# A change to a kernel

A Trainium2 kernel in raw Bass. Each change is traced through the code before it is run; then its result is given, and at the end why.

## The inputs

The reference program's inputs, by name, type and shape:

~~~text
x: float32 [16, 100, 512]
ctx_1024: float32 [16, 722, 512]
mask_BxSxS2_ff0: float32 [16, 100, 722]
g_xattn: float32 [1]
g_ffn: float32 [1]
L0_xattn_Wq: float32 [512, 512]
L0_xattn_bq: float32 [512]
L0_xattn_Wk: float32 [512, 512]
L0_xattn_bk: float32 [512]
L0_xattn_Wv: float32 [512, 512]
L0_xattn_bv: float32 [512]
L0_xattn_Wo: float32 [512, 512]
L0_xattn_bo: float32 [512]
L0_ffn_w1: float32 [8, 512, 1024]
L0_ffn_b1: float32 [8, 1024]
L0_ffn_w2: float32 [8, 1024, 1024]
L0_ffn_b2: float32 [8, 1024]
L0_ffn_w3: float32 [8, 1024, 512]
L0_ffn_b3: float32 [8, 512]
L0_ffn_gate_w: float32 [512, 8]
L0_ffn_gate_b: float32 [8]
~~~

## The kernel

This version passes the check below. Parts that the changes do not touch are left out, as marked.

~~~python
from contextlib import ExitStack
import numpy as np
import concourse.bass as bass
from concourse import mybir
F32 = mybir.dt.float32
F32R = mybir.dt.float32r
I32 = mybir.dt.int32
U32 = mybir.dt.uint32
ALU = mybir.AluOpType
ACT = mybir.ActivationFunctionType
AX = mybir.AxisListType
P = 128
B, S, D = 16, 100, 512
T = 722
H, HD = 16, 32
DT = D // P
# ... lines 17 to 19 left out
TT = 121
TP = NT * TT
HALF = T // 2
EVEN = HALF + HALF % 2
HALVES = [(0, EVEN), (EVEN, EVEN)]
SCALE = float(HD) ** -0.5
EPS = 1e-5
# ... lines 27 to 45 stand in the diff
EARLIER, IN_ALL = 64, 128
def build(nc, x, ctx_in, mask, g_x, g_f, wq, bq, wk, bk, wv, bv, wo, bo,
          w1, b1, w2, b2, w3, b3, gw, gb, out):
    xs_dram = nc.dram_tensor("expert_in_rows", [ROWS, ROW], F32, kind="Internal").ap()
    top = ExitStack()
    with top:
        def sb(stack, name, shape, dt=F32):
            return stack.enter_context(nc.sbuf_tensor(name, shape, dt))
        def sem(name):
            return top.enter_context(nc.semaphore(name))
        bank_rows = top.enter_context(nc.psum_tensor("bank_rows", [P, 8, 512], F32))
# ... lines 57 to 74 stand in the diff
    bk_loaded = sem("bk_loaded")
    small_loaded = sem("small_loaded")
# ... lines 77 to 81 left out
    ident_step = sem("ident_step")
    pads_zero = sem("pads_zero")
# ... lines 84 to 89 stand in the diff
    xln_loaded = sem("xln_loaded")
    xres_loaded = sem("xres_loaded")
# ... lines 92 to 126 left out
    y_ready = sem("y_ready")
# ... lines 128 to 140 left out
    mem = ExitStack()
    with mem:
        wq_sb = sb(mem, "wq_sb", [P, DT, D])
        wo_sb = sb(mem, "wo_sb", [P, DT, D])
        wk_hl = [sb(mem, f"wk_{n}", [P, DT, D], F32R) for n in ("high", "low")]
        wv_hl = [sb(mem, f"wv_{n}", [P, DT, D], F32R) for n in ("high", "low")]
# ... lines 147 to 157 left out
        ctx_t = [sb(mem, f"ctx_t_{n}", [P, DT, TP], F32R) for n in ("high", "low")]
        k_t = sb(mem, "k_t", [P, DT, 2, 2 * EVEN], F32R)
        v_sb = sb(mem, "v_sb", [TT, NT, H, 2, HD], F32R)
        q_pad = [sb(mem, f"q_pad_{n}", [P, DT, HQ, S], F32R) for n in ("high", "low")]
# ... lines 162 to 181 left out
        before = sb(mem, "before", [S, S])
# ... lines 183 to 185 left out
        next_row = sb(mem, "next_row", [P, E])
# ... lines 187 to 196 left out
        either = sb(mem, "either", [S, E])
        row_of = sb(mem, "row_of", [S, E])
# ... lines 199 to 216 stand in the diff
            pads = (ctx_sb[96:TT, NT - 1, :], eps[:], q_pad[0][:].bitcast(F32), q_pad[1][:].bitcast(F32),
                    probs[:, :, T:TP])
            for k, (pad, value) in enumerate(zip(pads, (0.0, EPS, 0.0, 0.0, 0.0))):
                nc.gpsimd.memset(pad, value).then_inc(pads_zero, 1)
                pool.wait_ge(pads_zero, k + 1)
            nc.gpsimd.memset(ident[:], 0.0).then_inc(ident_step, 1)
            pool.wait_ge(ident_step, 1)
            nc.gpsimd.affine_select(out=ident[:], in_=ident[:], compare_op=ALU.not_equal, fill=1.0,
                                    base=0, pattern=[[-1, P]], channel_multiplier=1).then_inc(ident_step, 1)
            nc.gpsimd.memset(filling[:], 0.0).then_inc(fill_step, 1)
            pool.wait_ge(fill_step, 1)
            for t in range(TPB):
                nc.gpsimd.iota(filling[:, t, D:D + 1].bitcast(I32), [[0, 1]], base=B * S + t * P,
                               channel_multiplier=1).then_inc(fill_step, 1)
                pool.wait_ge(fill_step, t + 2)
# ... lines 232 to 240 stand in the diff
            for dst, value in ((before, 0.0), (ones, 1.0), (up_to, 1.0)):
                nc.gpsimd.memset(dst[:], value).then_inc(route_consts, 1)
                made += 1
                pool.wait_ge(route_consts, made)
            nc.gpsimd.affine_select(out=before[:], in_=before[:], compare_op=ALU.is_ge, fill=1.0,
                                    base=0, pattern=[[-1, S]], channel_multiplier=1).then_inc(route_consts, 1)
            made += 1
            pool.wait_ge(route_consts, made)
# ... lines 249 to 254 stand in the diff
                pool.sem_inc(scatter_go, 1)
                for k in range(2):
                    nc.gpsimd.indirect_dma_start(
                        out=xs_dram, out_offset=bass.IndirectOffsetOnAxis(ap=pair_row[:, k:k + 1], axis=0),
                        in_=x2[:, k, :], in_offset=None).then_inc(rows_scattered, 16)
            with pool.Fori(0, B) as b:
                scatter(b)
            pool.wait_ge(rows_scattered, 32 * B)
        @block.sync
        def _(sp):
            def load_ctx(n):
                src = batch_rows(ctx_in, n)
                for i in range(NT):
                    rows = min(TT, T - i * TT)
                    sp.dma_start(ctx_sb[0:rows, i, :], src[i * TT:i * TT + rows, :]).then_inc(ctx_loaded, 16)
# ... lines 270 to 630 left out
        def _(dve):
# ... lines 632 to 775 left out
            def make_table():
                done = [0]
                def then(ins):
                    done[0] += 1
                    ins.then_inc(table_step, 1)
# ... lines 781 to 801 stand in the diff
                    for i in range(0 if b is None else 4, NT):
# ... lines 803 to 848 left out
            dve.wait_ge(route_consts, ROUTE_CONSTS)
# ... lines 850 to 855 left out
CHUNKS_OF = (DT, HT, HT // 2)
EARLY = 5
AHEAD = [(0, k, 0) for k in range(CHUNKS_OF[0])] + [(1, k, 0) for k in range(EARLY)]
# ... lines 859 to 874 stand in the diff
    xs_transposed = sem("xs_transposed")
    xs_hi = sem("xs_hi")
    xs_lo = sem("xs_lo")
    h1_ready = sem("h1_ready")
# ... lines 879 to 881 left out
    h2_ready = sem("h2_ready")
# ... lines 883 to 903 stand in the diff
        xs_sb = sb(mem, "xs_sb", [P, TPB, ROW])
        next_number = sb(mem, "next_number", [P, TPB], U32)
        next_weight = sb(mem, "next_weight", [P, TPB])
# ... lines 907 to 917 stand in the diff
        def before_in_stage(i, ahead):
            if ahead:
                return AHEAD[i - STAGES] if i >= STAGES else None
            if i >= STAGES:
                return IN_BLOCK[i - STAGES]
            which, k, of_next = IN_BLOCK[i - STAGES]
            return which, k, of_next - 1
# ... lines 925 to 939 stand in the diff
                last = before_in_stage(i, ahead)
                if last is not None:
                    sp.wait_ge(chunk_lo[last[0]], CHUNKS_OF[last[0]] * (n + last[2]) + last[1] + 1)
                rows, _, kt = chunk_source(which, k)
                src = as_rows((w1, w2, w3)[which][bass.ds(e, 1), rows, :]).rearrange("(t p) n -> p t n", p=P)
# ... lines 945 to 969 stand in the diff
                if has_next:
                    e_next, row_next = expert(n + 1), first_row_of(n + 1)
                for i, (_, _, of_next) in enumerate(IN_BLOCK):
# ... lines 973 to 995 stand in the diff
                pool.sem_inc(pool_go, 1)
            def read_carried(n):
# ... lines 998 to 1000 left out
                nc.gpsimd.tensor_copy(next_number[:], xs_sb[:, :, D].bitcast(U32)).then_inc(carried_loaded, 1)
# ... lines 1002 to 1036 stand in the diff
        def _(pe):
            def transpose_rows(n):
                pe.wait_ge(xs_loaded, 16 * n + 16)
                for t in range(TPB):
                    if not (isinstance(n, int) and n == 0):
                        pe.wait_ge(xs_lo, TPB * (n - 1) + t + 1)
                    for c in range(DT):
                        last = nc.tensor.transpose(xt_bank[t][:, c * P:(c + 1) * P],
                                                   xs_sb[:, t, c * P:(c + 1) * P], ident[:])
                    last.then_inc(xs_transposed, 1)
            def hidden(n, layer):
                src, kt = hidden_input(layer)
                w = w_hl[layer]
                ready, g_done, hi_done, lo_done = layer_sems[layer]
# ... lines 1051 to 1054 left out
                for m, k in tiles:
                    if k == 0 and m >= 4:
                        pe.wait_ge(g_done, HT * n + m - 3)
                    elif k == 0 and layer == 1:
                        pe.wait_ge(h1_gelu, HT * n + m + 5)
                    if m == 0:
                        pe.wait_ge(chunk_lo[layer], CHUNKS_OF[layer] * n + k + 1)
                        if layer == 1:
                            pe.wait_ge(h1_lo, HT * n + k + 1)
                    for s, (a, c) in enumerate(PRODUCTS):
                        last = nc.tensor.matmul(mm_bank[m % 4][:, 0:BLOCK], w[a][:, k, m * P:(m + 1) * P],
                                                src[c][:, k, :], start=(k == 0 and s == 0),
                                                stop=(k == kt - 1 and s == 2))
                    if k == kt - 1:
                        last.then_inc(ready, 1)
# ... lines 1070 to 1076 stand in the diff
                            pe.wait_ge(h2_lo, HT * n + k + 1)
                        for s, (a, c) in enumerate(PRODUCTS):
                            last = nc.tensor.matmul(y_bank[t][:], h_hl[1][a][:, k, t * P:(t + 1) * P],
# ... lines 1080 to 1094 stand in the diff
            src = stage[:, place_in_ring(i, ahead)[0], :].rearrange("p (t n) -> p t n", t=kt)
            return src, w_hl[which][0][:, tiles, :], w_hl[which][1][:, tiles, :]
        def numbers(part):
            return [IN_BLOCK.index(c) for c in part]
        @block.scalar
        def _(act):
# ... lines 1101 to 1107 stand in the diff
                nc.scalar.activation(hi, src, ACT.Copy).then_inc(chunk_hi[which], 1)
            def rows_high(n):
                for t in range(TPB):
                    act.wait_ge(xs_transposed, TPB * n + t + 1)
                    src = xt_bank[t][:].rearrange("p (c s) -> p c s", c=DT)
                    nc.scalar.activation(xs_t[0][:, :, t * P:(t + 1) * P], src, ACT.Copy).then_inc(xs_hi, 1)
            def bias_of(n, layer, m):
                if isinstance(n, int):
                    return biases[:, n % 2, layer, m:m + 1]
                return biases[:, bass.ds(n % 2, 1), layer, m:m + 1].rearrange("p a b -> p (a b)")
            def gelu_tile(n, layer, m):
                ready, g_done, hi_done, lo_done = layer_sems[layer]
                act.wait_ge(ready, HT * n + m + 1)
                if m >= 2:
                    act.wait_ge(lo_done, HT * n + m - 1)
                elif layer == 1:
                    act.wait_ge(h1_lo, HT * n + HT - 1 + m)
                elif m == 0:
                    act.wait_ge(h2_lo, HT * n)
# ... lines 1127 to 1133 stand in the diff
                    if m % 2 and m // 2 < len(second_rest):
                        chunk_high(n, second_rest[m // 2])
                for m, i in enumerate(numbers(THIRD_AND_NEXT)):
                    gelu_tile(n, 1, m)
                    if m % 2 == 0 or has_next:
                        chunk_high(n, i)
                if has_next:
# ... lines 1141 to 1154 stand in the diff
                which, k, of_next = (AHEAD if ahead else IN_BLOCK)[i]
                dve.wait_ge(chunk_hi[which], CHUNKS_OF[which] * (n + of_next) + k + 1)
                src, hi, lo = chunk_places(i, ahead)
                nc.vector.tensor_tensor(lo, src, hi.bitcast(F32), ALU.subtract).then_inc(chunk_lo[which], 1)
            def rows_low(n):
                for t in range(TPB):
                    dve.wait_ge(xs_hi, TPB * n + t + 1)
                    src = xt_bank[t][:].rearrange("p (c s) -> p c s", c=DT)
                    at = slice(t * P, (t + 1) * P)
                    nc.vector.tensor_tensor(xs_t[1][:, :, at], src, xs_t[0][:, :, at].bitcast(F32),
                                            ALU.subtract).then_inc(xs_lo, 1)
            def split_tile(n, layer, m):
                ready, g_done, hi_done, lo_done = layer_sems[layer]
                hi, lo = (h_hl[layer][a][:, m, :] for a in (0, 1))
                dve.wait_ge(g_done, HT * n + m + 1)
                nc.vector.tensor_copy(hi, gelu[:, m % 2, :]).then_inc(hi_done, 1)
# ... lines 1171 to 1181 stand in the diff
                for m in range(HT):
                    split_tile(n, 0, m)
                    if m % 2 and m // 2 < len(second_rest):
                        chunk_low(n, second_rest[m // 2])
                for m, i in enumerate(numbers(THIRD_AND_NEXT)):
                    split_tile(n, 1, m)
                    if m % 2 == 0 or has_next:
                        chunk_low(n, i)
                if has_next:
                    rows_low(n + 1)
# ... lines 1192 to 1204 stand in the diff
        "L0_ffn_w3", "L0_ffn_b3", "L0_ffn_gate_w", "L0_ffn_gate_b"]
# ... lines 1206 to 1223 left out
~~~

## The check

Each version is built for the chip and then run in the instruction-level simulator with its race detector on. The run must end, and the outputs must be finite and agree with the reference within bounds. A version can fail by a data race, a semaphore race, a deadlock, NaN or inf, wrong values, a read of memory that it has not written, or a refusal by the build. The simulator fills memory that was never written with NaN and refuses most reads of bytes that still belong to an earlier tile.

## Change 1, to the kernel above

~~~diff
--- before.py
+++ after.py
@@ -27,19 +27,22 @@
 E, HID = 8, 1024
 HT = HID // P
 BLOCK = 256
-NBLOCKS = (2 * B * S + E * (BLOCK - 1)) // BLOCK
-REGION = B * S + BLOCK
+UNITS = (2 * B * S + E * (P - 1)) // P
+NSMALL = E
+NBIG = (UNITS - NSMALL) // 2
+REGION = -(-B * S // P) * P
 SPARE_ROW = E * REGION
 ROWS = SPARE_ROW + BLOCK
 ROW = D + 2
-MAXB = -(-B * S // BLOCK)
+MAXB = -(-B * S // P)
+MAXPAIRS = MAXB // 2
 TPB = BLOCK // P
 BIG = float(np.finfo(np.float32).max)
 PRODUCTS = ((0, 0), (0, 1), (1, 0))
 SCORE_BUFS = 3
 LN_STEPS = 6
 PADS = 5
-ROUTE_CONSTS = 12
+ROUTE_CONSTS = 14
 STEP_EITHER = 11
 ROUTE_STEPS = STEP_EITHER + 10
 HELD_AFTER = (5, 6)
@@ -57,18 +60,17 @@
         banks = [bank_rows[:, i, :] for i in range(8)]
         ident = sb(top, "ident", [P, P])
         filling = sb(top, "filling", [P, TPB, ROW])
-        expert_end = sb(top, "expert_end", [1, E], I32)
-        block_expert = sb(top, "block_expert", [1, NBLOCKS], I32)
-        block_row = sb(top, "block_row", [1, NBLOCKS], I32)
-        attention(nc, sb, sem, bank_rows, banks, ident, filling, expert_end, block_expert, block_row,
+        block_expert = sb(top, "block_expert", [1, NSMALL + NBIG], I32)
+        block_row = sb(top, "block_row", [1, NSMALL + NBIG], I32)
+        attention(nc, sb, sem, bank_rows, banks, ident, filling, block_expert, block_row,
                   xs_dram, x, ctx_in, mask, g_x, g_f, wq, bq, wk, bk, wv, bv, wo, bo, gw, gb, out)
-        experts(nc, sb, sem, banks, ident, filling, expert_end, block_expert, block_row,
+        experts(nc, sb, sem, banks, ident, filling, block_expert, block_row,
                 xs_dram, w1, b1, w2, b2, w3, b3, out)
 def batch_rows(a, n):
     return a[n] if isinstance(n, int) else a[bass.ds(n, 1), :, :].rearrange("a s d -> (a s) d")
 def out_rows(out, n):
     return out[n * S:(n + 1) * S, :] if isinstance(n, int) else out[bass.ds(n * S, S), :]
-def attention(nc, sb, sem, bank_rows, banks, ident, filling, expert_end, block_expert, block_row,
+def attention(nc, sb, sem, bank_rows, banks, ident, filling, block_expert, block_row,
               xs_dram, x, ctx_in, mask, g_x, g_f, wq, bq, wk, bk, wv, bv, wo, bo, gw, gb, out):
     score_bank, pt_bank, o_bank = banks[0:4], banks[4:6], banks[6:8]
     score_pair = [bank_rows[0:S, 2 * k:2 * k + 2, :] for k in range(2)]
@@ -84,6 +86,7 @@
     gates_ready = sem("gates_ready")
     fill_step = sem("fill_step")
     spare_filled = sem("spare_filled")
+    regions_filled = sem("regions_filled")
     route_consts = sem("route_consts")
     ctx_loaded = sem("ctx_loaded")
     mask_loaded = sem("mask_loaded")
@@ -199,18 +202,25 @@
         row_pick = sb(mem, "row_pick", [S, 2, E])
         row_f = sb(mem, "row_f", [S, 2])
         pair_row = sb(mem, "pair_row", [S, 2], U32)
-        block_rows_below = sb(mem, "block_rows_below", [1, E, MAXB])
-        block_id = sb(mem, "block_id", [1, NBLOCKS, E])
-        block_start = sb(mem, "block_start", [1, NBLOCKS])
+        rows_below = sb(mem, "rows_below", [1, E, MAXB])
+        pair_below = sb(mem, "pair_below", [1, E, MAXPAIRS])
+        big_id = sb(mem, "big_id", [1, NBIG, E])
+        big_start = sb(mem, "big_start", [1, NBIG])
+        small_id = sb(mem, "small_id", [1, NSMALL])
         pairs_of = sb(mem, "pairs_of", [1, E])
         over = sb(mem, "over", [1, E, MAXB])
-        blocks_of = sb(mem, "blocks_of", [1, E])
-        blocks_end = sb(mem, "blocks_end", [1, E])
+        over_pair = sb(mem, "over_pair", [1, E, MAXPAIRS])
+        units_of = sb(mem, "units_of", [1, E])
+        blocks_of = sb(mem, "blocks_of", [1, 2, E])
+        blocks_end = sb(mem, "blocks_end", [1, 2, E])
         up_to = sb(mem, "up_to", [1, E, E])
-        blocks_to = sb(mem, "blocks_to", [1, E, E])
+        blocks_to = sb(mem, "blocks_to", [1, 2, E, E])
         shift = sb(mem, "shift", [1, E])
-        ended = sb(mem, "ended", [1, 2, NBLOCKS, E])
-        table_f = sb(mem, "table_f", [1, 3, NBLOCKS])
+        ended = sb(mem, "ended", [1, 2, NBIG, E])
+        table_f = sb(mem, "table_f", [1, 3, NBIG])
+        small_f = sb(mem, "small_f", [1, 7, NSMALL])
+        small_ended = sb(mem, "small_ended", [1, 4, NSMALL, E])
+        pair_step = sb(mem, "pair_step", [1, E - 1])
         block = mem.enter_context(nc.Block())
         @block.gpsimd
         def _(pool):
@@ -232,9 +242,11 @@
             made = 0
             for dst, pattern, step in ((expert_id, [[1, E]], 0), (first_row, [[REGION, E]], 0),
                                        (next_row, [[REGION, E]], 0), (token, [[0, 1]], 1),
-                                       (block_rows_below, [[0, E], [BLOCK, MAXB]], 0),
-                                       (block_id, [[1, NBLOCKS], [0, E]], 0), (block_start, [[BLOCK, NBLOCKS]], 0)):
-                nc.gpsimd.iota(dst[:], pattern, base=0, channel_multiplier=step,
+                                       (rows_below, [[0, E], [P, MAXB]], 0),
+                                       (pair_below, [[0, E], [BLOCK, MAXPAIRS]], 0),
+                                       (big_id, [[1, NBIG], [0, E]], 0), (big_start, [[BLOCK, NBIG]], 0),
+                                       (small_id, [[1, NSMALL]], 0)):
+                nc.gpsimd.iota(dst[:], pattern, base=P if dst is pair_below else 0, channel_multiplier=step,
                                allow_small_or_imprecise_dtypes=True).then_inc(route_consts, 1)
                 made += 1
                 pool.wait_ge(route_consts, made)
@@ -249,6 +261,10 @@
             nc.gpsimd.affine_select(out=up_to[:], in_=up_to[:], compare_op=ALU.is_ge, fill=0.0,
                                     base=0, pattern=[[1, E], [-1, E]], channel_multiplier=0).then_inc(route_consts, 1)
             assert made + 1 == ROUTE_CONSTS
+            for e in range(E):
+                pool.dma_start(xs_dram[e * REGION:(e + 1) * REGION, :].rearrange("(t p) d -> p t d", p=P),
+                               filling[:, 0:1, :].broadcast_to([P, REGION // P, ROW])).then_inc(regions_filled, 16)
+            pool.wait_ge(regions_filled, 16 * E)
             def scatter(b):
                 pool.wait_ge(route_step, ROUTE_STEPS * b + ROUTE_STEPS)
                 pool.wait_ge(x2_copied, b + 1)
@@ -781,21 +797,51 @@
                     dve.wait_ge(table_step, done[0])
                 def across(ap, n):
                     return ap.rearrange("p (o a) -> p o a", o=1).broadcast_to([ap.shape[0], n, ap.shape[1]])
-                then(nc.vector.tensor_copy(expert_end[:], next_row[0:1, :]))
+                def down(ap, n):
+                    return ap.rearrange("p (a o) -> p a o", o=1).broadcast_to([1, ap.shape[1], n])
                 then(nc.vector.tensor_tensor(pairs_of[:], next_row[0:1, :], first_row[0:1, :], ALU.subtract))
-                then(nc.vector.tensor_tensor(over[:], pairs_of[:].rearrange("p (e o) -> p e o", o=1).broadcast_to([1, E, MAXB]),
-                                             block_rows_below[:], ALU.is_gt))
-                then(nc.vector.reduce_sum(blocks_of[:], over[:], AX.X))
-                then(nc.vector.tensor_tensor(blocks_to[:], across(blocks_of[:], E), up_to[:], ALU.mult))
+                then(nc.vector.tensor_tensor(over[:], down(pairs_of[:], MAXB), rows_below[:], ALU.is_gt))
+                then(nc.vector.tensor_tensor(over_pair[:], down(pairs_of[:], MAXPAIRS), pair_below[:], ALU.is_gt))
+                then(nc.vector.reduce_sum(units_of[:], over[:], AX.X))
+                then(nc.vector.reduce_sum(blocks_of[:, 0], over_pair[:], AX.X))
+                then(nc.vector.scalar_tensor_tensor(blocks_of[:, 1], blocks_of[:, 0], -2.0, units_of[:],
+                                                    ALU.mult, ALU.add))
+                for a in range(2):
+                    then(nc.vector.tensor_tensor(blocks_to[:, a], across(blocks_of[:, a], E), up_to[:], ALU.mult))
                 then(nc.vector.reduce_sum(blocks_end[:], blocks_to[:], AX.X))
-                then(nc.vector.tensor_tensor(ended[:, 0], across(blocks_end[:], NBLOCKS), block_id[:], ALU.is_le))
+                after, is_after, half_unit, expert_s, expert_p, row_s, row_p = (small_f[:, k, :] for k in range(7))
+                then(nc.vector.tensor_scalar(after, small_id[:], blocks_end[:, 1, E - 1:E], None, ALU.subtract))
+                then(nc.vector.tensor_scalar(is_after, after, 0.0, None, ALU.is_ge))
+                then(nc.vector.tensor_scalar(half_unit, after, float(2 * NBIG), 0.5, ALU.add, ALU.mult))
+                then(nc.vector.tensor_tensor(small_ended[:, 0], across(blocks_end[:, 1], NSMALL),
+                                             down(small_id[:], E), ALU.is_le))
+                then(nc.vector.tensor_tensor(small_ended[:, 1], across(blocks_end[:, 0], NSMALL),
+                                             down(half_unit, E), ALU.is_le))
+                then(nc.vector.tensor_scalar(shift[:], blocks_of[:, 0], -float(BLOCK), float(REGION), ALU.mult, ALU.add))
+                then(nc.vector.tensor_tensor(pair_step[:], blocks_of[:, 0, 1:E], blocks_of[:, 0, 0:E - 1], ALU.subtract))
+                then(nc.vector.tensor_scalar(pair_step[:], pair_step[:], float(BLOCK), float(REGION), ALU.mult, ALU.add))
+                then(nc.vector.tensor_tensor(small_ended[:, 2, :, 0:E - 1], small_ended[:, 0, :, 0:E - 1],
+                                             across(pair_step[:], NSMALL), ALU.mult))
+                then(nc.vector.tensor_scalar(small_ended[:, 2, :, E - 1:E], small_ended[:, 0, :, E - 1:E],
+                                             float(REGION), None, ALU.mult))
+                then(nc.vector.tensor_tensor(small_ended[:, 3], small_ended[:, 1], across(shift[:], NSMALL), ALU.mult))
+                then(nc.vector.reduce_sum(small_f[:, 3:7, :], small_ended[:], AX.X))
+                then(nc.vector.scalar_tensor_tensor(row_p, half_unit, float(BLOCK), row_p, ALU.mult, ALU.add))
+                then(nc.vector.scalar_tensor_tensor(row_s, blocks_of[:, 0, 0:1].broadcast_to([1, NSMALL]),
+                                                    float(BLOCK), row_s, ALU.mult, ALU.add))
+                for of_odd, of_pair in ((expert_s, expert_p), (row_s, row_p)):
+                    then(nc.vector.tensor_tensor(of_pair, of_pair, of_odd, ALU.subtract))
+                    then(nc.vector.tensor_tensor(of_pair, of_pair, is_after, ALU.mult))
+                    then(nc.vector.tensor_tensor(of_odd, of_odd, of_pair, ALU.add))
+                then(nc.vector.tensor_scalar(block_expert[:, 0:NSMALL], expert_s, float(E - 1), None, ALU.min))
+                then(nc.vector.tensor_scalar(block_row[:, 0:NSMALL], row_s, float(SPARE_ROW), None, ALU.min))
+                then(nc.vector.tensor_tensor(ended[:, 0], across(blocks_end[:, 0], NBIG), big_id[:], ALU.is_le))
                 then(nc.vector.reduce_sum(table_f[:, 0, :], ended[:, 0], AX.X))
-                then(nc.vector.tensor_scalar(block_expert[:], table_f[:, 0, :], float(E - 1), None, ALU.min))
-                then(nc.vector.tensor_scalar(shift[:], blocks_of[:], -float(BLOCK), float(REGION), ALU.mult, ALU.add))
-                then(nc.vector.tensor_tensor(ended[:, 1], ended[:, 0], across(shift[:], NBLOCKS), ALU.mult))
+                then(nc.vector.tensor_scalar(block_expert[:, NSMALL:], table_f[:, 0, :], float(E - 1), None, ALU.min))
+                then(nc.vector.tensor_tensor(ended[:, 1], ended[:, 0], across(shift[:], NBIG), ALU.mult))
                 then(nc.vector.reduce_sum(table_f[:, 1, :], ended[:, 1], AX.X))
-                then(nc.vector.tensor_tensor(table_f[:, 2, :], table_f[:, 1, :], block_start[:], ALU.add))
-                then(nc.vector.tensor_scalar(block_row[:], table_f[:, 2, :], float(SPARE_ROW), None, ALU.min))
+                then(nc.vector.tensor_tensor(table_f[:, 2, :], table_f[:, 1, :], big_start[:], ALU.add))
+                then(nc.vector.tensor_scalar(block_row[:, NSMALL:], table_f[:, 2, :], float(SPARE_ROW), None, ALU.min))
             def between(b, n):
                 if n is not None:
                     dve.wait_ge(xln_loaded, 16 * n + 16)
@@ -859,16 +905,16 @@
 SECOND_REST = [(1, k, 0) for k in range(EARLY, CHUNKS_OF[1])]
 THIRD_AND_NEXT = [c for k in range(CHUNKS_OF[2]) for c in ((2, k, 0), (0, k, 1))]
 NEXT_SECOND = [(1, k, 1) for k in range(EARLY)]
-ROWS_AT_START = (2, 3)
 IN_BLOCK = SECOND_REST + THIRD_AND_NEXT + NEXT_SECOND
 STAGES = 4
 ROWS_BEFORE = len(SECOND_REST) + 6
-def experts(nc, sb, sem, banks, ident, filling, expert_end, block_expert, block_row,
+def experts(nc, sb, sem, banks, ident, filling, block_expert, block_row,
             xs_dram, w1, b1, w2, b2, w3, b3, out):
     mm_bank, y_bank, xt_bank = banks[0:4], banks[4:6], banks[6:8]
     chunk_loaded = [sem(f"chunk_loaded_{i}") for i in range(STAGES)]
     chunk_hi = [sem(f"w{i}_hi") for i in (1, 2, 3)]
     chunk_lo = [sem(f"w{i}_lo") for i in (1, 2, 3)]
+    plain_loaded = [[sem(f"plain_w{i}_loaded_{k}") for k in range(2)] for i in (1, 2, 3)]
     bias_loaded = sem("bias_loaded")
     b3_loaded = sem("b3_loaded")
     xs_loaded = sem("xs_loaded")
@@ -883,21 +929,40 @@
     h2_gelu = sem("h2_gelu")
     h2_hi = sem("h2_hi")
     h2_lo = sem("h2_lo")
+    small_xs_loaded = sem("small_xs_loaded")
+    small_transposed = sem("small_transposed")
+    small_xt = sem("small_xt")
+    small_hidden = sem("small_hidden")
+    small_gelu = sem("small_gelu")
     y_ready = sem("ye_ready")
     carried_loaded = sem("carried_loaded")
     carried_step = sem("carried_step")
+    small_carried = sem("small_carried")
     y_biased = sem("y_biased")
     y_weighed = sem("y_weighed")
     pool_go = sem("pool_go")
     small_go = sem("small_go")
-    first_tail_filled = sem("first_tail_filled")
-    tails_filled = sem("tails_filled")
     rows_added = sem("rows_added")
     layer_sems = ((h1_ready, h1_gelu, h1_hi, h1_lo), (h2_ready, h2_gelu, h2_hi, h2_lo))
     mem = ExitStack()
     with mem:
-        w_hl = [[sb(mem, f"w{i}_{n}", [P, kt, cols], F32R) for n in ("high", "low")]
-                for i, (kt, cols) in enumerate(((DT, HID), (HT, HID), (HT, D)), start=1)]
+        start = -(-nc.sbuf_base // 32) * 32
+        shapes = ((DT, HID), (HT, HID), (HT, D))
+        at = [start]
+        for kt, cols in shapes:
+            at += [at[-1] + kt * cols * 4, at[-1] + 2 * kt * cols * 4]
+        h_at = at[-1]
+        sb(mem, "arena", [P, (h_at + 4 * HT * BLOCK * 4 - start) // 4 + 8])
+        def placed(name, shape, dt, offset):
+            return nc.alloc_sbuf_tensor_at(name, shape, dt, offset=offset)
+        w_hl = [[placed(f"w{i + 1}_{n}", [P, *shapes[i]], F32R, at[2 * i + a]) for a, n in enumerate(("high", "low"))]
+                for i in range(3)]
+        plain = [[placed(f"plain_w{i + 1}_{a}", [P, *shapes[i]], F32, at[2 * i + a]) for a in range(2)]
+                 for i in range(3)]
+        h_hl = [[placed(f"h{i + 1}_{n}", [P, HT, BLOCK], F32R, h_at + (2 * i + a) * HT * BLOCK * 4)
+                 for a, n in enumerate(("high", "low"))] for i in range(2)]
+        small_h = [placed(f"small_h{i + 1}", [P, HT, P], F32, h_at + i * HT * P * 4) for i in range(2)]
+        small_x = placed("small_x", [P, 2, DT, P], F32, h_at + HT * BLOCK * 4)
         stage = sb(mem, "stage", [P, STAGES, HID])
         biases = sb(mem, "biases", [P, 2, 2, HT])
         b3_sb = sb(mem, "b3_sb", [P, D])
@@ -907,11 +972,11 @@
         number = sb(mem, "number", [P, TPB], U32)
         weight = sb(mem, "weight", [P, TPB])
         xs_t = [sb(mem, f"xs_t_{n}", [P, DT, BLOCK], F32R) for n in ("high", "low")]
-        h_hl = [[sb(mem, f"h{i}_{n}", [P, HT, BLOCK], F32R) for n in ("high", "low")] for i in (1, 2)]
         gelu = sb(mem, "gelu", [P, 2, BLOCK])
         y_biased_sb = sb(mem, "y_biased_sb", [P, TPB, D])
         y_sb = sb(mem, "y_sb", [P, TPB, D])
         block = mem.enter_context(nc.Block())
+        SMALL_HIDDEN = 2 * HT
         def place_in_ring(i, ahead):
             at = i if ahead else len(AHEAD) + i
             return at % STAGES, at // STAGES
@@ -925,15 +990,13 @@
         def chunk_source(which, k):
             kt = 1 if which < 2 else 2
             return slice(k * kt * P, (k + 1) * kt * P), slice(k * kt, (k + 1) * kt), kt
-        def tail_rows(end):
-            return xs_dram[bass.ds(end, BLOCK), :].rearrange("(t p) d -> p t d", p=P)
         def as_rows(ap):
             return ap.rearrange("a k n -> (a k) n")
         @block.sync
         def _(sp):
             def expert(n):
-                return sp.value_load(block_expert[0:1, n:n + 1] if isinstance(n, int)
-                                     else block_expert[0:1, bass.ds(n, 1)], min_val=0, max_val=E - 1)
+                at = slice(NSMALL + n, NSMALL + n + 1) if isinstance(n, int) else bass.ds(n + NSMALL, 1)
+                return sp.value_load(block_expert[0:1, at], min_val=0, max_val=E - 1)
             def load_chunk(n, e, i, ahead=False):
                 which, k, of_next = (AHEAD if ahead else IN_BLOCK)[i]
                 stage_no, _ = place_in_ring(i, ahead)
@@ -945,25 +1008,30 @@
                 dst = stage[:, stage_no, :].rearrange("p (t n) -> p t n", t=kt)
                 sp.dma_start(dst, src).then_inc(chunk_loaded[stage_no], 16)
             def first_row_of(n):
-                return sp.value_load(block_row[0:1, n:n + 1] if isinstance(n, int)
-                                     else block_row[0:1, bass.ds(n, 1)], min_val=0, max_val=SPARE_ROW)
-            def load_small(n, e, row):
+                at = slice(NSMALL + n, NSMALL + n + 1) if isinstance(n, int) else bass.ds(n + NSMALL, 1)
+                return sp.value_load(block_row[0:1, at], min_val=0, max_val=SPARE_ROW)
+            def load_biases(n, e):
+                for i, vec in enumerate((b1, b2)):
+                    sp.dma_start(biases_of(n)[:, i, :],
+                                 vec[bass.ds(e, 1), :, :].rearrange("a p t -> (a p) t")).then_inc(bias_loaded, 16)
+            def load_rows(n, e, row):
                 if not (isinstance(n, int) and n == 0):
                     sp.wait_ge(h1_gelu, HT * (n - 1) + 1)
                     sp.sem_inc(small_go, 1)
                     sp.wait_ge(xs_transposed, TPB * n)
                     sp.wait_ge(carried_loaded, 2 * n)
-                    sp.wait_ge(tails_filled, 16 * E)
+                else:
+                    sp.wait_ge(small_transposed, NSMALL)
+                    sp.wait_ge(small_carried, 2 * NSMALL)
                 src = xs_dram[bass.ds(row, BLOCK), :].rearrange("(t p) d -> p t d", p=P)
                 sp.dma_start(xs_sb[:], src).then_inc(xs_loaded, 16)
-                for i, vec in enumerate((b1, b2)):
-                    sp.dma_start(biases_of(n)[:, i, :],
-                                 vec[bass.ds(e, 1), :, :].rearrange("a p t -> (a p) t")).then_inc(bias_loaded, 16)
+                if isinstance(n, int) and n == 0:
+                    sp.wait_ge(small_gelu, SMALL_HIDDEN * (NSMALL - 1))
+                load_biases(n, e)
             def biases_of(n):
                 return biases[:, n % 2] if isinstance(n, int) else biases[:, bass.ds(n % 2, 1)].rearrange("p a i t -> p (a i) t")
             def load_b3(n, e):
-                if not (isinstance(n, int) and n == 0):
-                    sp.wait_ge(y_biased, TPB * n)
+                sp.wait_ge(y_biased, NSMALL + TPB * n)
                 sp.dma_start(b3_sb[:], b3[bass.ds(e, 1), :].broadcast_to([P, D])).then_inc(b3_loaded, 16)
             def loads(n, has_next):
                 e_now = expert(n)
@@ -973,23 +1041,63 @@
                     if i == len(SECOND_REST):
                         load_b3(n, e_now)
                     if i == ROWS_BEFORE and has_next:
-                        load_small(n + 1, e_next, row_next)
+                        load_rows(n + 1, e_next, row_next)
                     if not of_next:
                         load_chunk(n, e_now, i)
                     elif has_next:
                         load_chunk(n, e_next, i)
-            e = expert(0)
-            row = first_row_of(0)
-            end = sp.value_load(expert_end[0:1, bass.ds(e, 1)], min_val=0, max_val=SPARE_ROW)
-            sp.dma_start(tail_rows(end), filling[:]).then_inc(first_tail_filled, 16)
-            for i in range(len(AHEAD)):
-                if i == ROWS_AT_START[0]:
-                    sp.wait_ge(first_tail_filled, 16)
-                    load_small(0, e, row)
+            def small_expert(j):
+                return sp.value_load(block_expert[0:1, j:j + 1], min_val=0, max_val=E - 1)
+            def load_small_rows(j, e):
+                row = sp.value_load(block_row[0:1, j:j + 1], min_val=0, max_val=SPARE_ROW)
+                if j >= 2:
+                    sp.wait_ge(small_transposed, j - 1)
+                    sp.wait_ge(small_carried, 2 * (j - 1))
+                sp.dma_start(xs_sb[:, j % 2, :], xs_dram[bass.ds(row, P), :]).then_inc(small_xs_loaded, 16)
+                if j >= 2:
+                    sp.wait_ge(small_gelu, SMALL_HIDDEN * (j - 1))
+                load_biases(j, e)
+            def load_plain(j, e, which):
+                kt, cols = shapes[which]
+                src = as_rows((w1, w2, w3)[which][bass.ds(e, 1), :, :]).rearrange("(t p) n -> p t n", p=P)
+                for part in range(kt // DT):
+                    t = slice(part * DT, (part + 1) * DT)
+                    sp.dma_start(plain[which][j % 2][:, t, :], src[:, t, :]).then_inc(plain_loaded[which][j % 2], 16)
+            def load_small_b3(j, e):
+                sp.wait_ge(y_biased, j)
+                sp.dma_start(b3_sb[:], b3[bass.ds(e, 1), :].broadcast_to([P, D])).then_inc(b3_loaded, 16)
+            e = [small_expert(j) for j in range(2)]
+            for j in range(2):
+                if j == 0:
+                    load_plain(j, e[j], 0)
+                    load_small_rows(j, e[j])
+                else:
+                    load_small_rows(j, e[j])
+                    load_plain(j, e[j], 0)
+                load_plain(j, e[j], 1)
+                if j == 0:
+                    sp.dma_start(b3_sb[:], b3[bass.ds(e[0], 1), :].broadcast_to([P, D])).then_inc(b3_loaded, 16)
+                load_plain(j, e[j], 2)
+            for j in range(2, NSMALL):
+                e_now, e_before = small_expert(j), small_expert(j - 1)
+                sp.wait_ge(small_hidden, SMALL_HIDDEN * (j - 2) + HT)
+                load_plain(j, e_now, 0)
+                sp.wait_ge(small_hidden, SMALL_HIDDEN * (j - 1))
+                load_plain(j, e_now, 1)
+                load_small_b3(j - 1, e_before)
+                load_small_rows(j, e_now)
+                sp.wait_ge(y_ready, j - 1)
+                load_plain(j, e_now, 2)
+            e_last, e, row = small_expert(NSMALL - 1), expert(0), first_row_of(0)
+            for i in range(STAGES):
                 load_chunk(0, e, i, ahead=True)
-            with sp.Fori(0, NBLOCKS - 1) as n:
+            load_small_b3(NSMALL - 1, e_last)
+            load_rows(0, e, row)
+            for i in range(STAGES, len(AHEAD)):
+                load_chunk(0, e, i, ahead=True)
+            with sp.Fori(0, NBIG - 1) as n:
                 loads(n, True)
-            loads(NBLOCKS - 1, False)
+            loads(NBIG - 1, False)
         @block.gpsimd
         def _(pool):
             def go():
@@ -1002,35 +1110,55 @@
                 nc.gpsimd.tensor_copy(next_weight[:], xs_sb[:, :, D + 1]).then_inc(carried_loaded, 1)
             def take_carried(n):
                 pool.wait_ge(carried_loaded, 2 * n + 2)
-                pool.wait_ge(rows_added, 16 * TPB * n)
+                pool.wait_ge(rows_added, 16 * (NSMALL + TPB * n))
                 go()
                 nc.gpsimd.tensor_copy(number[:], next_number[:]).then_inc(carried_step, 1)
                 nc.gpsimd.tensor_copy(weight[:], next_weight[:]).then_inc(carried_step, 1)
             def add_rows(n):
                 for t in range(TPB):
                     pool.wait_ge(carried_step, 2 * n + 2)
-                    pool.wait_ge(y_biased, TPB * n + t + 1)
+                    pool.wait_ge(y_biased, NSMALL + TPB * n + t + 1)
                     go()
                     nc.gpsimd.tensor_scalar(y_sb[:, t, :], y_biased_sb[:, t, :], weight[:, t:t + 1], None,
                                             ALU.mult).then_inc(y_weighed, 1)
-                    pool.wait_ge(y_weighed, TPB * n + t + 1)
-                    pool.wait_ge(rows_added, 16 * (TPB * n + t))
+                    pool.wait_ge(y_weighed, NSMALL + TPB * n + t + 1)
+                    pool.wait_ge(rows_added, 16 * (NSMALL + TPB * n + t))
                     go()
                     nc.gpsimd.indirect_dma_start(
                         out=out, out_offset=bass.IndirectOffsetOnAxis(ap=number[:, t:t + 1], axis=0),
                         in_=y_sb[:, t, :], in_offset=None, compute_op=ALU.add).then_inc(rows_added, 16)
+            def read_small(j):
+                t = j % 2
+                pool.wait_ge(small_xs_loaded, 16 * j + 16)
+                if j >= 2:
+                    pool.wait_ge(rows_added, 16 * (j - 1))
+                nc.gpsimd.tensor_copy(number[:, t:t + 1], xs_sb[:, t, D:D + 1].bitcast(U32)).then_inc(small_carried, 1)
+                nc.gpsimd.tensor_copy(weight[:, t:t + 1], xs_sb[:, t, D + 1:D + 2]).then_inc(small_carried, 1)
+            def add_small(j):
+                t = j % 2
+                pool.wait_ge(small_carried, 2 * j + 2)
+                pool.wait_ge(y_biased, j + 1)
+                nc.gpsimd.tensor_scalar(y_sb[:, t, :], y_biased_sb[:, t, :], weight[:, t:t + 1], None,
+                                        ALU.mult).then_inc(y_weighed, 1)
+                pool.wait_ge(y_weighed, j + 1)
+                if j > 0:
+                    pool.wait_ge(rows_added, 16 * j)
+                nc.gpsimd.indirect_dma_start(
+                    out=out, out_offset=bass.IndirectOffsetOnAxis(ap=number[:, t:t + 1], axis=0),
+                    in_=y_sb[:, t, :], in_offset=None, compute_op=ALU.add).then_inc(rows_added, 16)
+            read_small(0)
+            for j in range(NSMALL):
+                if j + 1 < NSMALL:
+                    read_small(j + 1)
+                add_small(j)
             read_carried(0)
             take_carried(0)
-            pool.wait_ge(chunk_lo[1], CHUNKS_OF[1])
-            for e in range(E):
-                end = pool.value_load(expert_end[0:1, e:e + 1], min_val=e * REGION, max_val=e * REGION + B * S)
-                pool.dma_start(tail_rows(end), filling[:]).then_inc(tails_filled, 16)
-            with pool.Fori(0, NBLOCKS - 1) as n:
+            with pool.Fori(0, NBIG - 1) as n:
                 read_carried(n + 1)
                 add_rows(n)
                 take_carried(n + 1)
-            add_rows(NBLOCKS - 1)
-            pool.wait_ge(rows_added, 16 * TPB * NBLOCKS)
+            add_rows(NBIG - 1)
+            pool.wait_ge(rows_added, 16 * (NSMALL + TPB * NBIG))
         def hidden_input(layer):
             return (xs_t, DT) if layer == 0 else (h_hl[0], HT)
         @block.tensor
@@ -1070,7 +1198,7 @@
             def output(n):
                 for t in range(TPB):
                     if t == 0:
-                        pe.wait_ge(y_biased, TPB * n)
+                        pe.wait_ge(y_biased, NSMALL + TPB * n)
                     for k in range(HT):
                         if t == 0:
                             pe.wait_ge(chunk_lo[2], CHUNKS_OF[2] * n + k // 2 + 1)
@@ -1080,15 +1208,56 @@
                                                     w_hl[2][c][:, k, :], start=(k == 0 and s == 0),
                                                     stop=(k == HT - 1 and s == 2))
                     last.then_inc(y_ready, 1)
-            transpose_rows(0)
-            with pe.Fori(0, NBLOCKS - 1) as n:
+            def small_transpose(j):
+                pe.wait_ge(small_xs_loaded, 16 * j + 16)
+                for c in range(DT):
+                    last = nc.tensor.transpose(xt_bank[j % 2][:, c * P:(c + 1) * P],
+                                               xs_sb[:, j % 2, c * P:(c + 1) * P], ident[:])
+                last.then_inc(small_transposed, 1)
+            def small_layer(j, layer):
+                kt = shapes[layer][0]
+                if layer == 0:
+                    pe.wait_ge(small_xt, j + 1)
+                for m in range(HT):
+                    done = SMALL_HIDDEN * j + HT * layer + m
+                    if done >= 4:
+                        pe.wait_ge(small_gelu, done - 3)
+                    for k in range(kt):
+                        if m == 0 and k % DT == 0:
+                            pe.wait_ge(plain_loaded[layer][j % 2], 16 * (kt // DT * (j // 2) + k // DT + 1))
+                        if m == 0 and layer == 1:
+                            pe.wait_ge(small_gelu, SMALL_HIDDEN * j + k + 1)
+                        src = small_x[:, j % 2, k, :] if layer == 0 else small_h[0][:, k, :]
+                        last = nc.tensor.matmul(mm_bank[m % 4][:, 0:P], plain[layer][j % 2][:, k, m * P:(m + 1) * P],
+                                                src, start=(k == 0), stop=(k == kt - 1))
+                    last.then_inc(small_hidden, 1)
+            def small_output(j):
+                if j >= 2:
+                    pe.wait_ge(y_biased, j - 1)
+                for k in range(HT):
+                    if k % DT == 0:
+                        pe.wait_ge(plain_loaded[2][j % 2], 16 * (HT // DT * (j // 2) + k // DT + 1))
+                    pe.wait_ge(small_gelu, SMALL_HIDDEN * j + HT + k + 1)
+                    last = nc.tensor.matmul(y_bank[j % 2][:], small_h[1][:, k, :], plain[2][j % 2][:, k, :],
+                                            start=(k == 0), stop=(k == HT - 1))
+                last.then_inc(y_ready, 1)
+            small_transpose(0)
+            for j in range(NSMALL):
+                small_layer(j, 0)
+                small_layer(j, 1)
+                if j + 1 < NSMALL:
+                    small_transpose(j + 1)
+                else:
+                    transpose_rows(0)
+                small_output(j)
+            with pe.Fori(0, NBIG - 1) as n:
                 hidden(n, 0)
                 hidden(n, 1)
                 transpose_rows(n + 1)
                 output(n)
-            hidden(NBLOCKS - 1, 0)
-            hidden(NBLOCKS - 1, 1)
-            output(NBLOCKS - 1)
+            hidden(NBIG - 1, 0)
+            hidden(NBIG - 1, 1)
+            output(NBIG - 1)
         def chunk_places(i, ahead):
             which, k, _ = (AHEAD if ahead else IN_BLOCK)[i]
             _, tiles, kt = chunk_source(which, k)
@@ -1101,7 +1270,8 @@
             def chunk_high(n, i, ahead=False):
                 which, k, of_next = (AHEAD if ahead else IN_BLOCK)[i]
                 if k == 0 and not ahead:
-                    act.wait_ge((h1_ready, h2_ready, y_ready)[which], (HT, HT, TPB)[which] * (n + of_next))
+                    done = (h1_ready, h2_ready, y_ready)[which]
+                    act.wait_ge(done, (HT, HT, TPB)[which] * (n + of_next) + (NSMALL if which == 2 else 0))
                 stage_no, loads = place_in_ring(i, ahead)
                 act.wait_ge(chunk_loaded[stage_no], 16 * (len(IN_BLOCK) // STAGES * n + loads + 1))
                 src, hi, _ = chunk_places(i, ahead)
@@ -1127,7 +1297,7 @@
                 nc.scalar.activation(gelu[:, m % 2, :], mm_bank[m % 4][:, 0:BLOCK], ACT.Gelu,
                                      bias=bias_of(n, layer, m)).then_inc(g_done, 1)
             def body(n, has_next):
-                act.wait_ge(bias_loaded, 32 * n + 32)
+                act.wait_ge(bias_loaded, 32 * (NSMALL + n) + 32)
                 second_rest = numbers(SECOND_REST)
                 for m in range(HT):
                     gelu_tile(n, 0, m)
@@ -1141,14 +1311,24 @@
                     rows_high(n + 1)
                     for i in numbers(NEXT_SECOND):
                         chunk_high(n, i)
+            def small_gelu_tile(j, layer, m):
+                act.wait_ge(small_hidden, SMALL_HIDDEN * j + HT * layer + m + 1)
+                nc.scalar.activation(small_h[layer][:, m, :], mm_bank[m % 4][:, 0:P], ACT.Gelu,
+                                     bias=bias_of(j, layer, m)).then_inc(small_gelu, 1)
             nc.scalar.preload_act_table_set("gelu_and_others")
-            for i in range(len(AHEAD)):
-                if i == ROWS_AT_START[1]:
-                    rows_high(0)
+            for j in range(NSMALL):
+                act.wait_ge(bias_loaded, 32 * j + 32)
+                for layer in range(2):
+                    for m in range(HT):
+                        small_gelu_tile(j, layer, m)
+                        if j == NSMALL - 1 and layer == 1 and m % 2 == 1:
+                            chunk_high(0, m // 2, ahead=True)
+            rows_high(0)
+            for i in range(CHUNKS_OF[0], len(AHEAD)):
                 chunk_high(0, i, ahead=True)
-            with act.Fori(0, NBLOCKS - 1) as n:
+            with act.Fori(0, NBIG - 1) as n:
                 body(n, True)
-            body(NBLOCKS - 1, False)
+            body(NBIG - 1, False)
         @block.vector
         def _(dve):
             def chunk_low(n, i, ahead=False):
@@ -1171,11 +1351,11 @@
                 dve.wait_ge(hi_done, HT * n + m + 1)
                 nc.vector.tensor_tensor(lo, gelu[:, m % 2, :], hi.bitcast(F32), ALU.subtract).then_inc(lo_done, 1)
             def bias_rows(n):
-                dve.wait_ge(b3_loaded, 16 * n + 16)
+                dve.wait_ge(b3_loaded, 16 * (NSMALL + n) + 16)
                 for t in range(TPB):
-                    dve.wait_ge(y_ready, TPB * n + t + 1)
+                    dve.wait_ge(y_ready, NSMALL + TPB * n + t + 1)
                     if t == 0:
-                        dve.wait_ge(y_weighed, TPB * n)
+                        dve.wait_ge(y_weighed, NSMALL + TPB * n)
                     nc.vector.tensor_tensor(y_biased_sb[:, t, :], y_bank[t][:], b3_sb[:], ALU.add).then_inc(y_biased, 1)
             def body(n, has_next):
                 second_rest = numbers(SECOND_REST)
@@ -1192,13 +1372,30 @@
                     for i in numbers(NEXT_SECOND):
                         chunk_low(n, i)
                 bias_rows(n)
-            for i in range(len(AHEAD)):
-                if i == ROWS_AT_START[1]:
+            def small_copy(j):
+                dve.wait_ge(small_transposed, j + 1)
+                nc.vector.tensor_copy(small_x[:, j % 2, :, :],
+                                      xt_bank[j % 2][:].rearrange("p (c s) -> p c s", c=DT)).then_inc(small_xt, 1)
+            def small_bias(j):
+                dve.wait_ge(b3_loaded, 16 * j + 16)
+                dve.wait_ge(y_ready, j + 1)
+                if j >= 2:
+                    dve.wait_ge(y_weighed, j - 1)
+                nc.vector.tensor_tensor(y_biased_sb[:, j % 2, :], y_bank[j % 2][:], b3_sb[:], ALU.add).then_inc(y_biased, 1)
+            small_copy(0)
+            for j in range(NSMALL):
+                if j + 1 < NSMALL:
+                    small_copy(j + 1)
+                else:
+                    for i in range(CHUNKS_OF[0]):
+                        chunk_low(0, i, ahead=True)
                     rows_low(0)
-                chunk_low(0, i, ahead=True)
-            with dve.Fori(0, NBLOCKS - 1) as n:
+                    for i in range(CHUNKS_OF[0], len(AHEAD)):
+                        chunk_low(0, i, ahead=True)
+                small_bias(j)
+            with dve.Fori(0, NBIG - 1) as n:
                 body(n, True)
-            body(NBLOCKS - 1, False)
+            body(NBIG - 1, False)
 _INS = ["x", "ctx_1024", "mask_BxSxS2_ff0", "g_xattn", "g_ffn",
         "L0_xattn_Wq", "L0_xattn_bq", "L0_xattn_Wk", "L0_xattn_bk", "L0_xattn_Wv", "L0_xattn_bv",
         "L0_xattn_Wo", "L0_xattn_bo", "L0_ffn_w1", "L0_ffn_b1", "L0_ffn_w2", "L0_ffn_b2",
~~~

### Trace

1. Hunks in order.
 - Constants: NBLOCKS=20 becomes UNITS=(3200+1016)//128=32, NSMALL=8, NBIG=12. REGION=1664, MAXB=13, MAXPAIRS=6, ROUTE_CONSTS=14.
 - Tables: `block_expert`/`block_row` become [1,20]; `expert_end` goes.
 - Pool: nine iotas, and region fills on `regions_filled`.
 - `make_table`: odd-unit and pair tables.
 - `experts`: an arena with overlaid `w_hl`, `plain`, `h_hl`, `small_h`, `small_x`; new semaphores `plain_loaded`, `small_*`.
 - sp, pool, PE, ACT, DVE: eight small blocks of 128 rows before twelve big ones; `y_ready`, `y_biased`, `y_weighed`, `rows_added`, `bias_loaded`, `b3_loaded` are offset by NSMALL.

2. Route constants. Nine iotas, three memsets and two affine_selects make 14, equal to ROUTE_CONSTS. `pair_below` has base 128, so `pairs_of > 128+256i` counts units//2: 129 rows give one pair, 385 give two. Thirteen units give six pairs, which is MAXPAIRS.

3. Capacity. Units U are at most 32 and odd units O at most 8. Pairs are (U-O)/2; those beyond 12 number at most (8-O)/2, and 8-O small slots remain, two per pair. They fit.

4. Table arithmetic. `blocks_of[:,1]` = units-2*pairs. For slot s of expert e, the `pair_step` prefix sum gives e*1664+256*(pairs_e-pairs_0), and adding 256*pairs_0 gives the last unit's row. For slots after the odds, `half_unit`=(after+24)/2 gives pair 12, 12.5 and so on; times 256 it yields rows 0 and 128 of the pair. If every expert has ended, the row is at least 13312 and is clamped to SPARE_ROW, the expert to 7. `reduce_sum(small_f[:, 3:7, :], small_ended[:])` maps four planes onto `expert_s, expert_p, row_s, row_p`, as unpacked. Both parts of plane 2 are written first.

5. Region fill. Is every padding row defined? Eight DMAs of [128,13,514] cover rows 0 to 13311, and `pool.wait_ge(regions_filled, 16 * E)` waits for the full total before any scatter. Row numbers 1600+p are unique inside each aligned unit, so no index repeats within one indirect DMA from filler.

6. Space. Weights take 32768+65536+32768=131072 bytes, h takes 32768, slack 32. Stage 16384, biases 128, b3 2048, xs_sb 4112, four small tiles 32, xs_t 8192, gelu 2048, y tiles 8192 give 205008. The top tiles add 512+4112+160=4784: 209792 against about 212,800. It fits, with alignment room.

7. Overlays. `small_h` fills `h1_high` (2*4096=8192) and `small_x` 4096 bytes of `h1_low`. DVE first writes h1 after `small_bias(7)`, which waits `y_ready` 8, after PE's last `small_h` read. `chunk_high(0, 0, ahead)` writes `plain[0][0]`, last read by j=6; its ACT position follows `small_hidden` >= 122, past j=7 layer 0, which also covers the low half. w2 chunks are written after all gelus of j=7. w3 chunk k=0 waits `y_ready` >= 8. Closed by that `NSMALL if which == 2` term.

8. Banks. Small hidden tile `done` waits `small_gelu` >= done-3, so tile done-4 is evacuated. `small_output(7)` waits `small_gelu` 128 before `hidden(0)` reuses mm banks. `small_transpose(j+1)` reuses the bank `small_copy(j-1)` read, behind `small_xt` >= j. y bank: `y_biased` >= j-1. No conflict.

9. Deadlock. At j=2 sp waits `small_hidden` 8, then 16, `y_biased` 1, `small_transposed` 1, `small_carried` 2, `small_gelu` 16, `y_ready` 1; none needs a later sp load. At j=7 PE waits in `transpose_rows(0)` for `load_rows`, which needs `small_transposed` 8, `small_carried` 16 and, before it, `y_biased` 7; DVE did `small_bias(6)` already. DVE's `rows_low(0)` needs `xs_hi` from ACT, which needs only PE's transposes. It moves.

10. Pool. `read_small(j)` waits `rows_added` >= 16*(j-1), so DMA j-2 released `number` and `y_sb` slot j%2. Each scatter waits 16*j, so only one accumulate is in flight. `take_carried(0)` waits 128.

11. Load semaphores. Can a wait be met by another DMA's increments? sp issues `load_biases(0, e)` and `load_biases(1, e)` with nothing waited between them: the first j>=2 guard skips both. Four DMAs, 64 increments, are in flight on `bias_loaded`, and ACT waits `act.wait_ge(bias_loaded, 32 * j + 32)`, 32 for j=0. A DMA adds its 16 engine by engine, or 16-k at once. The Trainium skill's DMA page states that completion is not FIFO per issuing engine and that with two DMAs in flight on one semaphore the wait can pass before the first has landed. So j=1's increments can fill the 32 while a j=0 bias is outstanding.

12. The same for rows. `small_xs_loaded` takes j=0 and j=1 with no wait between; PE and Pool wait for 16 at j=0. The next load is no better ordered: j=2 waits only `small_transposed` >= 1 and `small_carried` >= 2, while j=1 may still be in flight.

13. The same for weights. `plain_loaded` is split by parity, which separates j from j+1. But w2 and w3 come in two DMAs on one semaphore, and PE waits 16*(2*(j//2)+k//4+1): 16 at j=0, k=0 with both parts in flight. Part 1's increments can meet the wait for part 0.

14. Did the old code have this? `load_small` waited `h1_gelu` and `xs_transposed` of the block before, which prove that block's biases and rows had landed, and `chunk_loaded` is one semaphore per stage. The small phase drops that ordering. Whether the attention loads share a semaphore in the same way is in left-out lines.

15. Weighing. Tables, overlays, banks and order of waits close. The open fault is the intermediate-count wait over several unordered DMAs, first met at `bias_loaded`, `small_xs_loaded` and `plain_loaded` for j=0. It stands on every run as a semaphore ambiguity, though its effect on data depends on timing. Values would come out right where DMAs land in issue order, so a pass remains possible if the detector takes one queue as ordered. The forecast is a semaphore race.

Verdict before the run: it fails with a semaphore race (chance of passing: 45 in 100).

### Result

The version failed with a semaphore race.

~~~text
SemaphoreRace: PE (I-4387) waits for semaphore $200 small_xs_loaded >= 16, which can be met by SP (I-3311) (incremented it to 16) and also by SP (I-3352) (incremented it to 32): on hardware the wait may pass after either.
~~~

## Trying a fix

Step 12 found it: the PE wait for `small_xs_loaded >= 16` sees SP's increments to 16 (j=0) and to 32 (j=1). Steps 11 and 13 name the same slip on `bias_loaded` and `plain_loaded`. Parity semaphores and full counts supply what is missing.

~~~diff
--- before.py
+++ after.py
@@ -930,5 +930,6 @@
     h2_hi = sem("h2_hi")
     h2_lo = sem("h2_lo")
-    small_xs_loaded = sem("small_xs_loaded")
+    small_xs_loaded = [sem(f"small_xs_loaded_{k}") for k in range(2)]
+    small_bias_loaded = [sem(f"small_bias_loaded_{k}") for k in range(2)]
     small_transposed = sem("small_transposed")
     small_xt = sem("small_xt")
@@ -1011,8 +1012,8 @@
                 at = slice(NSMALL + n, NSMALL + n + 1) if isinstance(n, int) else bass.ds(n + NSMALL, 1)
                 return sp.value_load(block_row[0:1, at], min_val=0, max_val=SPARE_ROW)
-            def load_biases(n, e):
+            def load_biases(n, e, loaded=bias_loaded):
                 for i, vec in enumerate((b1, b2)):
                     sp.dma_start(biases_of(n)[:, i, :],
-                                 vec[bass.ds(e, 1), :, :].rearrange("a p t -> (a p) t")).then_inc(bias_loaded, 16)
+                                 vec[bass.ds(e, 1), :, :].rearrange("a p t -> (a p) t")).then_inc(loaded, 16)
             def load_rows(n, e, row):
                 if not (isinstance(n, int) and n == 0):
@@ -1054,8 +1055,8 @@
                     sp.wait_ge(small_transposed, j - 1)
                     sp.wait_ge(small_carried, 2 * (j - 1))
-                sp.dma_start(xs_sb[:, j % 2, :], xs_dram[bass.ds(row, P), :]).then_inc(small_xs_loaded, 16)
+                sp.dma_start(xs_sb[:, j % 2, :], xs_dram[bass.ds(row, P), :]).then_inc(small_xs_loaded[j % 2], 16)
                 if j >= 2:
                     sp.wait_ge(small_gelu, SMALL_HIDDEN * (j - 1))
-                load_biases(j, e)
+                load_biases(j, e, small_bias_loaded[j % 2])
             def load_plain(j, e, which):
                 kt, cols = shapes[which]
@@ -1130,5 +1131,5 @@
             def read_small(j):
                 t = j % 2
-                pool.wait_ge(small_xs_loaded, 16 * j + 16)
+                pool.wait_ge(small_xs_loaded[j % 2], 16 * (j // 2) + 16)
                 if j >= 2:
                     pool.wait_ge(rows_added, 16 * (j - 1))
@@ -1210,5 +1211,5 @@
                     last.then_inc(y_ready, 1)
             def small_transpose(j):
-                pe.wait_ge(small_xs_loaded, 16 * j + 16)
+                pe.wait_ge(small_xs_loaded[j % 2], 16 * (j // 2) + 16)
                 for c in range(DT):
                     last = nc.tensor.transpose(xt_bank[j % 2][:, c * P:(c + 1) * P],
@@ -1224,6 +1225,6 @@
                         pe.wait_ge(small_gelu, done - 3)
                     for k in range(kt):
-                        if m == 0 and k % DT == 0:
-                            pe.wait_ge(plain_loaded[layer][j % 2], 16 * (kt // DT * (j // 2) + k // DT + 1))
+                        if m == 0 and k == 0:
+                            pe.wait_ge(plain_loaded[layer][j % 2], 16 * (kt // DT) * (j // 2 + 1))
                         if m == 0 and layer == 1:
                             pe.wait_ge(small_gelu, SMALL_HIDDEN * j + k + 1)
@@ -1236,6 +1237,6 @@
                     pe.wait_ge(y_biased, j - 1)
                 for k in range(HT):
-                    if k % DT == 0:
-                        pe.wait_ge(plain_loaded[2][j % 2], 16 * (HT // DT * (j // 2) + k // DT + 1))
+                    if k == 0:
+                        pe.wait_ge(plain_loaded[2][j % 2], 16 * (HT // DT) * (j // 2 + 1))
                     pe.wait_ge(small_gelu, SMALL_HIDDEN * j + HT + k + 1)
                     last = nc.tensor.matmul(y_bank[j % 2][:], small_h[1][:, k, :], plain[2][j % 2][:, k, :],
@@ -1298,5 +1299,5 @@
                                      bias=bias_of(n, layer, m)).then_inc(g_done, 1)
             def body(n, has_next):
-                act.wait_ge(bias_loaded, 32 * (NSMALL + n) + 32)
+                act.wait_ge(bias_loaded, 32 * n + 32)
                 second_rest = numbers(SECOND_REST)
                 for m in range(HT):
@@ -1318,5 +1319,5 @@
             nc.scalar.preload_act_table_set("gelu_and_others")
             for j in range(NSMALL):
-                act.wait_ge(bias_loaded, 32 * j + 32)
+                act.wait_ge(small_bias_loaded[j % 2], 32 * (j // 2) + 32)
                 for layer in range(2):
                     for m in range(HT):
~~~

Each small row or bias semaphore now gains increments for j only after its waiters have passed j-2, proved by `small_transposed`, `small_carried` or `small_gelu`. The plain weight waits count both parts. Big blocks keep `bias_loaded` alone, so its target loses NSMALL. Three more semaphores are needed, whose total rests on left-out lines. No new cycle appears, since SP issues both parts without a wait between. Wrong table values or a later race could still show, but a pass is likelier. Chance of passing: 77 in 100.

The patched version passed the check.

The pass confirms that the reported ambiguity is gone; the patched version was not run on a chip. The patch cures it: an uncounted row or bias increment now follows the wait on its semaphore. No run tested the bias and weight hunks alone, so neither is proven by itself. Waiting for both parts of w2 and w3 gives up the overlap of early matmuls with part 1's load. No further place to mend shows in the printed lines.

## Why change 1 failed

When several loads share a completion semaphore, an increment that a wait does not count must be ordered after that wait, or after the increments it does count. The row load of block 1 was neither. The message names the two row increments that could each meet the wait, and the Trainium skill's DMA page advises one semaphore per in-flight slot. Before the change, `load_small` for a later block waited `xs_transposed`, so the earlier wait had already passed.

A chip would be at risk as well (not run): that page reports stale partitions on trn2 from two in-flight DMAs on one semaphore.

The trace in hindsight. The trace's forecast was right. Steps 11 to 13 decided it. Step 12 names the reported semaphore, and the message settles step 15's doubt whether one queue counts as ordered.

Step 12 is false in "j=2 waits only `small_transposed` >= 1 and `small_carried` >= 2". `load_small_b3(1, ...)` first waits `y_biased` >= 1. That needs `small_output(0)`, which PE issues after `small_transpose(1)` has waited for 32. So block 1's rows have landed, and among the row loads only blocks 0 and 1 race.

Step 9 is false in "needs only PE's transposes": ACT reaches `rows_high(0)` after four `chunk_high` calls that wait on `chunk_loaded`. Nothing blocks there.

Step 14 left the attention loads open because their lines are left out. The patched version also mends the bias and weight waits of steps 11 and 13, which no message reported.

To carry over. When several loads share a completion semaphore, check for each wait that every increment it does not count is ordered after the wait, or after the increments it does count. If one is not, give the loads separate semaphores, order the later load, or wait for the full count, as the patch does for w2 and w3.
